# A change to a kernel

A Trainium2 kernel in raw Bass. Each change is traced through the code before it is run; then its result is given, and at the end why.

## The inputs

The reference program's inputs, by name, type and shape:

~~~text
x: float32 [12500, 128]
src: int32 [212500]
dst: int32 [212500]
edge_type_8: int32 [212500]
L0_gnn_w1: float32 [8, 128, 128]
L0_gnn_sl1: float32 [128, 128]
L0_gnn_b1: float32 [128]
L0_gnn_w2: float32 [8, 128, 128]
L0_gnn_sl2: float32 [128, 128]
L0_gnn_b2: float32 [128]
L1_gnn_W1: float32 [128, 128]
L1_gnn_b1: float32 [128]
L1_gnn_W2: float32 [128, 128]
L1_gnn_b2: float32 [128]
~~~

## The kernel

This version passes the check below. Parts that the changes do not touch are left out, as marked.

~~~python
import concourse.bass as bass
from concourse import mybir
from contextlib import ExitStack
F32 = mybir.dt.float32
I32 = mybir.dt.int32
BF16 = mybir.dt.bfloat16
U8 = mybir.dt.uint8
ALU = mybir.AluOpType
ACT = mybir.ActivationFunctionType
AX = mybir.AxisListType
P = 128
D = 128
N = 12500
E = 212500
NREL = 8
EPS = 1e-5
KG = 7
GN = 64
TN = 16
TK = TN * NREL
RING = 8
PAIR = 2
PR = RING // PAIR
PT = PAIR * KG
BUFS = 2
UN = RING * KG
TB = 119
NTB = 14
NT = TB * NTB
NG = NT // KG
IT = NG // RING
TILES = -(-E // P)
class Part:
    def __init__(self, at, tiles):
        self.at, self.tiles, self.groups = at, tiles, len(tiles)
        self.pairs = range(at, at + len(tiles) // PAIR)
    def of(self, h):
        return self.tiles[h - self.at * PAIR]
FULL = Part(0, [KG] * RING)
LEFT = Part(0, [min(KG, TILES - g * KG) for g in range(IT * RING, NG)])
LEFT_PARTS = [Part(0, LEFT.tiles[:PAIR]), Part(1, LEFT.tiles[PAIR:])]
ENDS = len(LEFT.pairs)
NGP = NG // PAIR
OFFS = 16
assert NT % KG == 0 and min(LEFT.tiles) > 0 and NG % PAIR == 0 and RING % PAIR == 0 and PR % BUFS == 0
assert LEFT.groups % PAIR == 0 and BUFS < ENDS < PR and PAIR == BUFS and PT <= OFFS
CH = 512
CB = CH // P
NCH = -(-N // CH)
LASTN = N - (NCH - 1) * CH
LASTB = -(-LASTN // P)
NB = (NCH - 1) * CB + LASTB
NPAD = NB * P
assert LASTB == 2
ACC = NPAD + GN
NODE_BITS = 5
NODES = 1 << NODE_BITS
COLS = GN // NODES + 1
SPOTS = COLS * NODES
DEG_COLS = NPAD // NODES
assert CH % NODES == 0 and NPAD % NODES == 0
DEG_PARTS = 4
DEG_ROWS = DEG_COLS // DEG_PARTS
assert DEG_COLS % DEG_PARTS == 0 and DEG_ROWS <= P
OWN = (UN - 2, UN - 1)
BY_SYNC, BY_ACT = range(2)
LIST = 16
LISTS = P // LIST
# ... lines 69 to 74 stand in the diff
TURN = PR - 1
assert LEFT_PARTS[1].at + len(LEFT_PARTS[1].pairs) == TURN and max(EARLY) <= PT + KG
class Chain:
    def __init__(self, eng, sem, base):
        self.eng, self.sem, self.base, self.n = eng, sem, base, 0
    def then(self, ins):
        ins.then_inc(self.sem, 1)
        self.n += 1
        self.eng.wait_ge(self.sem, self.base + self.n)
def gate(eng, passed):
    eng.sem_inc(passed, 1)
def bc_last(ap, n):
    return ap.unsqueeze(len(ap.shape)).broadcast_to([*ap.shape, n])
def build(nc, x, src, dst, rel, w1, sl1, b1, w2, sl2, b2, gw1, gb1, gw2, gb2, out):
    with ExitStack() as top:
        def sb(name, shape, dt=F32):
            return top.enter_context(nc.sbuf_tensor(name, shape, dt))
        def scratch(name, *shape):
            return nc.dram_tensor(name, shape, F32, kind="Internal").ap()
        x1_d, part_d, h_d = (scratch(n, NPAD, D) for n in ("x1_d", "part_d", "h_d"))
        dinv_d = scratch("dinv_d", NPAD)
        own_d = nc.dram_tensor("own_d", (IT + 1, len(OWN), P), I32, kind="Internal").ap()
        c = Shared()
        c.W = [sb("w1s", [P, NREL, D]), sb("w2s", [P, NREL, D])]
        c.SL = [sb("sl1s", [P, D]), sb("sl2s", [P, D])]
        c.B = [sb("b1s", [P, 1]), sb("b2s", [P, 1])]
        c.GW = [sb("gw1s", [P, D]), sb("gw2s", [P, D])]
        c.GB = [sb("gb1s", [P, 1]), sb("gb2s", [P, D])]
        c.ident = sb("ident", [P, P])
        c.zeros_bf = sb("zeros_bf", [P, P], BF16)
        c.zeros = c.zeros_bf[:, 0:1].broadcast_to([P, CH])
        c.one_bf = sb("one_bf", [P, 1], BF16)
        c.eps = sb("eps", [P, 1])
        c.src_i = sb("src_i", [P, NT + UN], I32)
        c.rows = sb("rows", [P, UN, D])
        c.idx = sb("idx", [P, UN], I32)
        c.node = sb("node", [P, NT])
        c.relf = sb("relf", [P, NT])
        c.lo_b = sb("lo_b", [P, NT])
        c.glo = sb("glo", [P, NG])
        c.key = sb("key", [P, NT])
        c.gs = sb("gs", [P, NG])
        c.off_i = sb("off_i", [1, NGP, OFFS], I32)
        c.gs_i = sb("gs_i", [1, NG], I32)
        c.gs8 = sb("gs8", [1, NG])
        c.list_i = [sb(f"list_i{o}", [1, P], I32) for o in range(len(OWN))]
        c.step_t, c.step_g, c.carry = sb("step_t", [P, 1]), sb("step_g", [P, 1]), sb("carry", [P, 1])
        c.found = sb("found", [NODES, DEG_COLS + COLS])
        c.deg = sb("deg", [DEG_ROWS, DEG_PARTS, NODES])
        c.dinv = sb("dinv", [P, NB])
        c.acc = sb("acc", [P, ACC])
        c.rounds_i = sb("rounds_i", [1, 2], I32)
        c.ends_i = sb("ends_i", [1, 1 + NCH], I32)
        c.top, c.own_d = top, own_d
        c.passed = top.enter_context(nc.semaphore("passed"))
        c.over = top.enter_context(nc.semaphore("over"))
        c.psum = [top.enter_context(nc.psum_tensor(f"bank{i}", [P, CH], F32)) for i in range(8)]
        c.iota = c.psum[IOTA_BANK][:, 0:TK]
        loads = [(c.W[0], w1.rearrange("r i o -> i r o")), (c.W[1], w2.rearrange("r i o -> i r o")),
                 (c.SL[0], sl1), (c.SL[1], sl2), (c.GW[0], gw1), (c.GW[1], gw2),
                 (c.B[0], b1.rearrange("(p a) -> p a", a=1)), (c.B[1], b2.rearrange("(p a) -> p a", a=1)),
                 (c.GB[0], gb1.rearrange("(p a) -> p a", a=1)), (c.GB[1], gb2.partition_broadcast(P))]
        c.early = early = Early(nc, top, c)
        last = Gathers(nc, top, c, "r3", h_d, 1, 2, 1, None)
        second = Gathers(nc, top, c, "r2", x1_d, 0, 1, PAIR, last)
        first = Gathers(nc, top, c, "r1", x, 0, 0, PAIR, second)
        with ExitStack() as ctx:
            prologue = Prologue(nc, ctx, c, early, Blocks(nc, ctx), (dst, src, rel), loads)
            tail = Tail1(nc, ctx, c, x, x1_d)
            one = relational_sum(nc, ctx, c, "r1", first, c.W[0], tail, prologue, None)
        with ExitStack() as ctx:
            tail = Tail2(nc, ctx, c, x, x1_d, part_d, h_d, dinv_d)
            two = relational_sum(nc, ctx, c, "r2", second, c.W[1], tail, None, early)
        with ExitStack() as ctx:
            tail = Tail3(nc, ctx, c, part_d, out)
# ... lines 150 to 187 left out
class Early:
    BATCH = CB
    def __init__(self, nc, top, c):
        def sb(name, shape, dt=F32):
            return top.enter_context(nc.sbuf_tensor(f"e_{name}", shape, dt))
# ... lines 193 to 195 left out
        self.chunk_in, self.spread, self.hot, self.found, self.fixed = (
            top.enter_context(nc.semaphore(f"e_{n}")) for n in ("chunk_in", "spread", "hot", "found", "fixed"))
# ... lines 198 to 213 left out
        batches, before = self.of(g)
# ... lines 215 to 236 left out
    def dve(self, dve, g):
        batches, before = self.of(g)
# ... lines 239 to 249 left out
        for b, tiles in enumerate(batches):
            dve.wait_ge(self.found, before + b + 1)
            for j, t in enumerate(tiles):
                if t % KG == 0 or j == 0:
                    dve.wait_ge(g.landed[t // KG], KG * 16)
# ... lines 255 to 261 left out
        batches, before = self.of(g)
# ... lines 263 to 265 left out
class Prologue:
    def __init__(self, nc, ctx, c, early, blocks, edges, loads):
        def sb(name, shape, dt=F32):
            return ctx.enter_context(nc.sbuf_tensor(f"p_{name}", shape, dt))
        def sem(name):
            return c.top.enter_context(nc.semaphore(f"p_{name}"))
        self.nc, self.c, self.early, self.blocks, self.edges, self.loads = nc, c, early, blocks, edges, loads
        w = NTB * P
        part = [c.acc[0:TB, i * w:(i + 1) * w] for i in range(6)]
# ... lines 275 to 278 left out
        self.own_i = sb("own_i", [IT, len(OWN), P], I32)
# ... lines 280 to 283 left out
        self.ilo, self.done, self.ends = sb("ilo", [P, IT]), sb("done", [P, IT]), sb("ends", [P, 1])
        self.iota_sb = sb("iota_sb", [P, TK])
        self.count, self.above = sb("count", [P, IT]), sb("above", [P, 1])
# ... lines 287 to 299 left out
        before = (NTB - 1) * TB
        of, r, done = self.edges[a], self.raw[a], self.raw_in[a]
# ... lines 302 to 307 left out
    def sync(self, sync):
# ... lines 309 to 313 left out
        sync.dma_start(self.own_i[:, :, :], self.edges[self.SRC][0:IT * UN * P].rearrange("(i u e) -> i u e", u=UN, e=P)[:, OWN[0]:UN, :]
                       ).then_inc(self.own_moved, 16)
        for to, of in self.loads:
            sync.dma_start(to[:], of).then_inc(self.weights_in, 16)
        sync.wait_ge(self.dve_cast, 3)
        sync.dma_start(self.c.own_d[0:IT], self.own_i[:, :, :]).then_inc(self.own_moved, 16)
        sync.dma_start(self.c.own_d[IT:IT + 1], self.own_i[0:1, :, :]).then_inc(self.own_moved, 16)
        sync.wait_ge(self.own_moved, 48)
        sync.wait_ge(self.ready, 1)
    def pool(self, pool):
# ... lines 324 to 328 left out
        pool.iota(self.count[:, :], [[1, IT]], base=1, channel_multiplier=0,
# ... lines 330 to 338 left out
    def pe(self, pe, idx_ready):
# ... lines 340 to 380 left out
        pe.transpose(c.psum[7][0:1, 0:P], self.ends[:, 0:1], c.ident[:, :]).then_inc(self.turned, 1)
# ... lines 382 to 405 left out
    def dve(self, dve, t, g):
# ... lines 407 to 437 left out
        ch.then(dve.tensor_reduce(self.ilo[:, :], c.glo[:, 0:IT * RING].rearrange("p (i h) -> p i h", h=RING), AX.X,
# ... lines 439 to 442 left out
        dve.tensor_reduce(self.ends[:, :], self.done[:, :], AX.X, ALU.max).then_inc(self.tiles, 1)
# ... lines 444 to 464 left out
        ch.then(dve.tensor_scalar(spi[:, 1:2], spi[:, 0:1], GN.bit_length() - 1, None, ALU.arith_shift_right))
# ... lines 466 to 473 left out
        for at, part in enumerate(LEFT_PARTS):
            first = IT * RING + part.at * PAIR
            ch.then(dve.tensor_reduce(sp[:, 6 + at:7 + at], c.glo[0:1, first:first + part.groups], AX.X, ALU.min))
# ... lines 477 to 484 left out
        dve.sem_inc(self.ready, 1)
# ... lines 486 to 490 left out
    gsb = bc_last(gs[:, :], KG)
    ch.then(dve.scalar_tensor_tensor(by_group(t2), gsb, float(GN - TN), by_group(start), ALU.add, ALU.min))
    ch.then(dve.tensor_scalar(c.gs8[:, :], gs[0:1, :], float(NREL), None, ALU.mult))
    by_pair = lambda ap: ap.rearrange("o (p j) -> o p j", j=PAIR)
    ch.then(dve.scalar_tensor_tensor(
        c.off_i[:, :, 0:PT].rearrange("o p (j k) -> o p j k", k=KG),
        t2[0:1, :].rearrange("o (p j k) -> o p j k", j=PAIR, k=KG), float(NREL),
        bc_last(by_pair(c.gs8[:, :]), KG), ALU.mult, ALU.subtract))
    ch.then(dve.tensor_scalar(c.gs_i[:, :], gs[0:1, :], float(NPAD), None, ALU.min))
    ch.then(dve.tensor_tensor(t2[:, :], c.node[:, :], t2[:, :], ALU.subtract))
def node_blocks(dve, c, ch, gs, b):
    ch.then(dve.tensor_copy(b.gs_low[:, :], gs[:, :]))
    ch.then(dve.tensor_scalar(b.gs_low[:, :], b.gs_low[:, :], NODES - 1, None, ALU.bitwise_and))
    ch.then(dve.tensor_copy(b.gs_block[:, :], b.gs_low[:, :]))
    ch.then(dve.tensor_tensor(b.gs_block[:, :], gs[:, :], b.gs_block[:, :], ALU.subtract))
    ch.then(dve.tensor_scalar(b.gb_i[:, :], b.gs_block[0:1, :], 1.0 / NODES, float(DEG_COLS), ALU.mult, ALU.min))
    ch.then(dve.tensor_tensor(by_group(b.spot), by_group(c.node), bc_last(b.gs_block[:, :], KG), ALU.subtract))
def windows(dve, c, ch, t, blocks):
    t1, t2 = t
    n = ch.n
    ch.then(dve.tensor_scalar(c.gs[:, :], c.glo[:, :], c.step_g[:, 0:1], None, ALU.add))
    if blocks:
        spot = blocks.spot
        node_blocks(dve, c, ch, c.gs, blocks)
        ch.then(dve.tensor_tensor(by_group(t1), by_group(c.node), bc_last(c.gs[:, :], KG), ALU.subtract))
        ch.then(dve.tensor_scalar(t2[:, :], t1[:, :], 0.0, None, ALU.is_ge))
        ch.then(dve.scalar_tensor_tensor(t2[:, :], t1[:, :], float(GN), t2[:, :], ALU.is_lt, ALU.mult))
        ch.then(dve.scalar_tensor_tensor(spot[:, :], spot[:, :], 1.0, t2[:, :], ALU.add, ALU.mult))
        ch.then(dve.tensor_scalar(c.carry[:, :], c.step_t[:, :], FAR, -1.0, ALU.mult, ALU.add))
        ch.then(dve.tensor_scalar(spot[:, :], spot[:, :], c.carry[:, 0:1], None, ALU.add))
    ch.then(dve.tensor_tensor(by_group(t1), by_group(c.lo_b), bc_last(c.gs[:, :], KG), ALU.max))
    ch.then(dve.tensor_scalar(t1[:, :], t1[:, :], c.step_t[:, 0:1], None, ALU.add))
    window_columns(dve, c, ch, c.gs, t1, t2)
    ch.then(dve.tensor_tensor(t1[:, :], c.node[:, :], t1[:, :], ALU.is_ge))
    ch.then(dve.scalar_tensor_tensor(t2[:, :], t2[:, :], float(NREL), c.relf[:, :], ALU.mult, ALU.add))
    ch.then(dve.scalar_tensor_tensor(t2[:, :], t2[:, :], 1.0, t1[:, :], ALU.add, ALU.mult))
    ch.then(dve.tensor_scalar(c.key[:, :], t2[:, :], -1.0, None, ALU.add))
    ch.then(dve.tensor_scalar(c.step_t[:, :], c.step_t[:, :], float(TN), None, ALU.add))
    ch.then(dve.tensor_scalar(c.carry[:, :], c.step_t[:, :], float(GN), float(GN), ALU.is_ge, ALU.mult))
    ch.then(dve.tensor_tensor(c.step_t[:, :], c.step_t[:, :], c.carry[:, :], ALU.subtract))
    ch.then(dve.tensor_tensor(c.step_g[:, :], c.step_g[:, :], c.carry[:, :], ALU.add))
    assert ch.n - n == window_steps(blocks)
def window_steps(blocks):
    return 28 if blocks else 16
FAR = 1048576.0
class Chunk:
    def __init__(self, q, k, m, s=0, b=CB):
        self.k, self.m, self.s, self.b, self.n = k, m, s, b, b * P
        self.last = s == 1
        self.i = q if self.last else q * (NCH - 1) + k
        self.free = m + 1 - s
        self.cols = bass.ds(k * CH, self.n)
        self.blocks = bass.ds(k * CB, b)
def last_two(q):
    m = q * NCH + (NCH - 2)
    return [Chunk(q, NCH - 2, m), Chunk(q, NCH - 1, m + 1, 1, LASTB)]
def passes_to(eng, c, k, iteration):
    since = eng.value_load(c.ends_i[0:1, bass.ds(k, 1)], min_val=0, max_val=IT)
    until = eng.value_load(c.ends_i[0:1, bass.ds(k + 1, 1)], min_val=0, max_val=IT)
    with eng.If(since < until):
        with eng.Fori(since, until) as i:
            iteration(i, FULL)
    eng.end_ifs()
def by_chunk(eng, c, q, iteration, early, late):
    def reach(k):
        passes_to(eng, c, k, iteration)
    early(eng, [Chunk(q, 0, q * NCH)])
    with eng.Fori(0, NCH - 2) as k:
        m = eng.snap(q * NCH + k)
        reach(k)
        late(eng, [Chunk(q, k, m)], [Chunk(q, k + 1, m + 1)])
    two = last_two(q)
    early(eng, two[1:])
    reach(NCH - 2)
    reach(NCH - 1)
# ... lines 566 to 571 stand in the diff
    tiles = part.of(h)
    return (tiles + 1) // 2 if part is not FULL and h >= (ENDS - 1) * PAIR else tiles
class Gathers:
    def __init__(self, nc, top, c, tag, table, which, turns, incs, then):
        def sem(name):
            return top.enter_context(nc.semaphore(f"{tag}_{name}"))
        self.c, self.table, self.which, self.incs = c, table, which, incs
        self.most = N // GN + 2 if which else 4 * (N // GN + 1) + 1
        self.turns, self.then = turns, then
        self.landed = [sem(f"landed{h}") for h in range(RING + PAIR)]
        assert [s.num - self.landed[0].num for s in self.landed] == list(range(RING + PAIR))
        self.own = [[sem(f"own{o}_{b}") for b in range(OWN_SEMS)] for o in range(len(OWN))]
        assert [s.num - self.landed[-1].num for own in self.own for s in own] == list(range(1, len(OWN) * OWN_SEMS + 1))
        self.list_in = [sem(f"list_in{o}") for o in range(len(OWN))]
        self.cleared = sem("cleared")
        self.idx_ready = sem("idx_ready")
        self.summed = sem("summed")
    def place(self, s):
        p, t = divmod(s, PT)
        return (p + self.turns * TURN) % PR * PT + t
    def start(self, pe):
        pe.sem_inc(self.summed, self.incs * PR)
    def pairs_summed(self, q, i, p):
        return q * (self.incs * NGP) + (i * (self.incs * PR) + self.incs * (p + 1))
    def cols(self, p):
        return self.c.idx[:, p * PT:(p + 1) * PT]
    def hand_over(self, act, rounds):
        act.wait_ge(self.idx_ready, rounds * ((IT + 1) * PR) + PR)
        act.sem_inc(self.then.idx_ready, PR)
    def begin(self, eng):
        if self.turns:
            eng.wait_ge(self.c.over, self.turns)
            gate(eng, self.c.passed)
    def take(self, act, p, q, i):
        act.wait_ge(self.idx_ready, (q * (IT + 1) + i - 1) * PR + p + 1)
        act.wait_ge(self.summed, self.pairs_summed(q, i, p))
        act.copy(self.cols(p), self.c.src_i[:, bass.ds(i * UN + p * PT, PT)]).then_inc(self.idx_ready, 1)
    def again(self, act, q):
        act.wait_ge(self.summed, q * (self.incs * NGP) + self.incs * (NGP + PR))
        for p in range(PR):
            self.take(act, p, q + 1, 0)
    def early(self, pool, rounds, stored):
        then, tiles = self.then, EARLY[self.then.turns]
        last, free = TURN, IT
        if tiles > PT:
            last, free = 0, IT + 1
        pool.wait_ge(self.summed, rounds * (self.incs * NGP) + self.incs * (free * PR + last + 1 - NGP))
        pool.wait_ge(stored, rounds * NCH)
        gate(pool, self.c.passed)
        for t in range(tiles):
            pool.indirect_dma_start(
                out=self.c.rows[:, then.place(t), :], out_offset=None, in_=then.table[0:HEAD, :],
# ... lines 624 to 630 stand in the diff
                pool.wait_ge(self.idx_ready, (q * (IT + 1) + i) * PR + p + 1)
                gate(pool, self.c.passed)
# ... lines 633 to 648 stand in the diff
        for own in self.own[BY_ACT]:
            pool.sem_inc(own, 1)
        one_round(0, EARLY[self.turns])
        if ready is not None:
            pool.wait_ge(ready, 1)
            gate(pool, self.c.passed)
        rounds = rounds_of(pool, self.c, self.which, self.most)
        with pool.If(rounds > 1):
            with pool.Fori(1, rounds) as q:
                pool.wait_ge(self.summed, q * (self.incs * NGP) + self.incs * PR)
                gate(pool, self.c.passed)
                landed = range(self.landed[0].num, self.landed[0].num + len(self.landed))
                pool.dma_reset(landed)
                pool.sem_clear(range(self.landed[0].num, self.own[-1][-1].num + 1))
                pool.sem_inc(self.cleared, 1)
                for own in self.own[BY_ACT]:
                    pool.sem_inc(own, 1)
                one_round(q)
        pool.end_ifs()
        if self.then is not None:
            self.early(pool, rounds, stored)
    def fetch_list(self, eng, o, i):
        eng.dma_start(self.c.list_i[o][0:1, :], self.c.own_d[bass.ds(i, 1), o, :]).then_inc(self.list_in[o], 16)
    def own_free(self, eng, o, q, i):
        eng.wait_ge(self.summed, self.pairs_summed(q, i, OWN[o] // PT))
        self.list_there(eng, o, q, i)
        gate(eng, self.c.passed)
    def list_there(self, eng, o, q, i):
        eng.wait_ge(self.list_in[o], q * (IT * 16) + i * 16 + 16 * (1 - o))
    def load_own(self, nc, eng, o, lists):
        c = self.c
        to, table = c.rows[:, self.place(OWN[o]), :].bitcast(U8), self.table.bitcast(U8).rearrange("n b -> (n b)")
        for first in [n * LIST for n in lists]:
            _, starts = nc.values_load_multi_w_load_instructions(
                c.list_i[o][0:1, first:first + LIST], engines=bass.OrderedEngineSet([eng.engine]),
                min_val=0, max_val=(N - 1) * ROW, skip_runtime_bounds_check_because="nodes of the graph")
            for row, start in enumerate(starts, first):
                eng.dma_start(to[row:row + 1, :], table[bass.ds(start, ROW)].unsqueeze(0)
                              ).then_inc(self.own[o][row // (P // OWN_SEMS)], 16)
    def wait_rows(self, pe, part, h, i, k):
        tiles, half = part.of(h), halves(part, h)
        assert OWN == (UN - 2, UN - 1)
# ... lines 691 to 697 stand in the diff
                for own in self.own[by]:
                    pe.wait_ge(own, i * rows + rows)
            elif by == BY_ACT:
                for own in self.own[by]:
                    pe.wait_ge(own, i * rows + 1)
        elif k == 0:
            pe.wait_ge(self.landed[h], (i * KG + half) * 16)
        elif k == half:
            pe.wait_ge(self.landed[RING + h % PAIR], (tiles - half) * 16)
def relational_sum(nc, ctx, c, tag, g, W, tail, prologue, early):
    def sb(name, shape, dt=F32):
        return ctx.enter_context(nc.sbuf_tensor(f"{tag}_{name}", shape, dt))
    def sem(name):
        return c.top.enter_context(nc.semaphore(f"{tag}_{name}"))
    most, summed = g.most, g.summed
    S = sb("S", [P, BUFS, PT, TK])
    agg = sb("agg", [P, RING, GN, NREL])
    t = [S[:, :, :, :].rearrange("p b k n -> p (b k n)")[:, 0:NT],
           agg[:, :, :, :].rearrange("p h n r -> p (h n r)")[:, 0:NT]]
    counts = prologue is not None
    hot = sb("hot", [P, BUFS, PT, SPOTS], BF16) if counts else None
    placed = sb("placed", [P, BUFS, PAIR, SPOTS], BF16) if counts else None
    hot_ready = sem("hot_ready")
    agg_out = sem("agg_out")
    mixed = sem("mixed")
    added = sem("added")
    counted = sem("counted")
    tallied = sem("tallied")
    steps, table_steps = sem("steps"), sem("table_steps")
    zeroed, zeros = prologue.zeroed if prologue else sem("zeroed"), 2
    agg_ps, mix_ps, cnt_ps = c.psum[0:2], c.psum[2], c.psum[5][0:NODES, 0:PAIR * COLS]
    NIT = IT + ENDS
    blocks = prologue and prologue.blocks
    def sync(sync):
        g.begin(sync)
        if prologue:
            prologue.sync(sync)
        else:
            early.sync(sync, g)
        tail.start_sync(sync)
        rows_and_chunks(nc, sync, c, g, tail, rounds_of(sync, c, 0, most))
        sync.sem_inc(c.over, 1)
    def scalar(act):
        g.begin(act)
        if prologue:
            prologue.act(act)
        tail.start_act(act)
        if early:
            early.zero(act, g, zeroed)
        rounds = rounds_of(act, c, 0, most)
        with act.Fori(0, rounds) as q:
            def iteration(i, part):
                if part is FULL:
                    indices_and_own(nc, act, g, q, i)
            by_chunk(act, c, q, iteration, tail.act_early, tail.act_late)
            g.list_there(act, BY_ACT, q, IT)
            g.again(act, q)
        tail.end_act(act, rounds)
        g.hand_over(act, rounds)
    def gpsimd(pool):
        if prologue:
            prologue.pool(pool)
        g.run(pool, prologue and prologue.ready, tail.stored)
    def tensor(pe):
        g.begin(pe)
        g.start(pe)
        pe.sem_inc(mixed, 1)
        tail.start_pe(pe)
        if prologue:
            prologue.pe(pe, g.idx_ready)
        else:
            early.pe(pe, g)
        rounds = rounds_of(pe, c, 0, most)
        with pe.Fori(0, rounds) as q:
            pe.wait_ge(hot_ready, q * NGP + 1)
            pe.wait_ge(g.cleared, q + 1)
            gate(pe, c.passed)
            def iteration(i, part):
                n = pe.snap(q * NG + i * RING)
                np = pe.snap(q * NGP + i * PR)
                def mix(at, h0, groups):
                    pe.wait_ge(agg_out, n + (h0 + groups + BUFS))
                    pe.wait_ge(added, q * NIT + i + (at + 1))
                    for r in range(NREL):
                        mm = pe.matmul(mix_ps[:, 0:groups * GN], W[:, r, :], agg[:, h0:h0 + groups, :, r],
                                       start=(r == 0), stop=(r == NREL - 1))
                    mm.then_inc(mixed, 1)
                for p in part.pairs:
                    pb = p % BUFS
                    _, offs = nc.values_load_multi_w_load_instructions(
                        c.off_i[0:1, bass.ds(i * PR + p, 1), :], engines=bass.OrderedEngineSet([pe.engine]),
                        min_val=0, max_val=(GN - TN) * NREL, skip_runtime_bounds_check_because="clamped on the chip")
                    for j in range(PAIR):
                        h = p * PAIR + j
                        pe.wait_ge(agg_out, n + (h + 1))
                        pe.matmul(agg_ps[j][:, :], c.zeros_bf[:, :], c.zeros, start=True, stop=False,
                                  skip_group_check=True)
                        if j == 0:
                            pe.wait_ge(hot_ready, np + (p + 1))
                            if counts:
                                pe.wait_ge(tallied, np + (p + 1))
                                for of in range(PAIR):
                                    for b in range(COLS):
                                        at = of * COLS + b
                                        mm = pe.matmul(cnt_ps[:, at:at + 1],
                                                       placed[:, pb, of, b * NODES:(b + 1) * NODES], c.one_bf[:, :],
                                                       start=True, stop=True)
                                mm.then_inc(counted, 1)
                        tiles = part.of(h)
                        for k in range(tiles):
                            g.wait_rows(pe, part, h, i, k)
                            mm = pe.matmul(agg_ps[j][:, bass.ds(offs[j * KG + k], TK)], c.rows[:, g.place(h * KG + k), :],
                                           S[:, pb, j * KG + k, :], start=False, stop=(k == tiles - 1),
                                           skip_group_check=True)
                        mm.then_inc(summed, 1)
                    if part is not FULL:
                        mix(p, p * PAIR, PAIR)
                if part is FULL:
                    mix(0, 0, RING)
            by_chunk(pe, c, q, iteration, tail.pe_early, tail.pe_late)
    def vector(dve):
        g.begin(dve)
        dve.sem_inc(added, 1)
        dve.sem_inc(agg_out, BUFS)
        dve.sem_inc(tallied, 1)
# ... lines 823 to 828 left out
        with dve.If(rounds > 1):
# ... lines 830 to 833 left out
        dve.end_ifs()
        def one_hot(p, q, i, ch):
            b = p % BUFS
            at = bass.ds(i * UN + p * PT, PT)
            dve.wait_ge(summed, g.pairs_summed(q, i, p - BUFS + PR))
            if counts:
                ch.then(dve.tensor_tensor(hot[:, b, :, :], spots.unsqueeze(1).broadcast_to([P, PT, SPOTS]),
                                          bc_last(blocks.spot[:, at], SPOTS), ALU.is_equal))
                with nc.allow_low_precision("counts of at most KG"):
                    dve.tensor_reduce(placed[:, b, :, :], hot[:, b, :, :].rearrange("p (j k) n -> p j n k", k=KG), AX.X,
                                      ALU.add)
            dve.tensor_tensor(S[:, b, :, :], c.iota[:, :].unsqueeze(1).broadcast_to([P, PT, TK]),
                              bc_last(c.key[:, at], TK), ALU.is_equal).then_inc(hot_ready, 1)
        spots = c.iota[:, 0:SPOTS]
        first_steps = BUFS if counts else 0
        def ahead(part, p):
            return part is FULL or p + BUFS < ENDS
        def part_steps(part):
            adds = part.groups - 1 if part is FULL else len(part.pairs) * (PAIR - 1)
            return (len(part.pairs) + sum(ahead(part, p) for p in part.pairs) if counts else 0) + adds
        left_steps = [part_steps(part) for part in LEFT_PARTS]
        round_steps = first_steps + IT * part_steps(FULL) + sum(left_steps)
        with dve.Fori(0, rounds) as q:
            with dve.If(rounds > 1):
                windows(dve, c, Chain(dve, table_steps, q * window_steps(blocks) + 2), t, blocks)
                gate(dve, c.passed)
            dve.end_ifs()
            ch = Chain(dve, steps, q * round_steps)
            for p in range(BUFS):
                one_hot(p, q, 0, ch)
            dve.wait_ge(zeroed, zeros)
            gate(dve, c.passed)
            def iteration(i, part):
                np = dve.snap(q * NGP + i * PR)
                before = left_steps[0] if part is LEFT_PARTS[1] else 0
                ch = Chain(dve, steps, q * round_steps + (i * part_steps(FULL) + (first_steps + before)))
                def load(table, most):
                    _, values = nc.values_load_multi_w_load_instructions(
                        table[0:1, bass.ds(i * RING + part.at * PAIR, part.groups)],
                        engines=bass.OrderedEngineSet([dve.engine]),
                        min_val=0, max_val=most, skip_runtime_bounds_check_because="clamped on the chip")
                    return values
                def add(at, starts):
                    dve.wait_ge(mixed, q * NIT + i + (at + 2))
                    for j, start in enumerate(starts):
                        window = c.acc[:, bass.ds(start, GN)]
                        ins = dve.tensor_tensor(window, window, mix_ps[:, j * GN:(j + 1) * GN], ALU.add)
                        if j < len(starts) - 1:
                            ch.then(ins)
                    ins.then_inc(added, 1)
                    dve.wait_ge(added, q * NIT + i + (at + 2))
                blocks_at = load(blocks.gb_i, DEG_COLS) if counts else None
                starts = load(c.gs_i, NPAD) if part is not FULL else None
                n = dve.snap(q * NG + i * RING)
                dve.wait_ge(mixed, q * NIT + i + 1)
                for p in part.pairs:
                    first = (p - part.at) * PAIR
                    for h in range(p * PAIR, (p + 1) * PAIR):
                        dve.wait_ge(summed, n + (h + 1 + RING))
                        dve.tensor_copy(agg[:, h, :, :], agg_ps[h % BUFS][:, :].rearrange("p (n r) -> p n r", r=NREL)
                                        ).then_inc(agg_out, 1)
                    if counts:
                        dve.wait_ge(counted, np + (p + 1))
                        for j in range(PAIR):
                            window = c.found[:, bass.ds(blocks_at[first + j], COLS)]
                            ins = dve.tensor_tensor(window, window, cnt_ps[:, j * COLS:(j + 1) * COLS], ALU.add)
                            if j < PAIR - 1:
                                ch.then(ins)
                        ins.then_inc(tallied, 1)
                    if ahead(part, p):
                        one_hot((p + BUFS) % PR, q, i + (p + BUFS) // PR, ch)
                    if part is not FULL:
                        add(p, starts[first:first + PAIR])
                if part is FULL:
                    add(0, load(c.gs_i, NPAD))
                gate(dve, c.passed)
                assert ch.n == part_steps(part)
            by_chunk(dve, c, q, iteration, tail.dve_early, tail.dve_late)
# ... lines 912 to 933 stand in the diff
    def sb(name, shape, dt=F32):
        return ctx.enter_context(nc.sbuf_tensor(f"{tag}_{name}", shape, dt))
    def sem(name):
        return c.top.enter_context(nc.semaphore(f"{tag}_{name}"))
    most, summed = g.most, g.summed
    S = sb("S", [P, BUFS, PT, GN])
    hot_ready = sem("hot_ready")
    added = sem("added")
    steps, table_steps, zeroed = sem("steps"), sem("table_steps"), sem("zeroed")
    sum_ps = c.psum[0:2]
    def sync(sync):
        g.begin(sync)
        early.sync(sync, g)
        tail.start_sync(sync)
        rows_and_chunks(nc, sync, c, g, tail, rounds_of(sync, c, 1, most))
    def scalar(act):
        g.begin(act)
        early.zero(act, g, zeroed)
        rounds = rounds_of(act, c, 1, most)
        with act.Fori(0, rounds) as q:
            def iteration(i, part):
                if part is FULL:
                    indices_and_own(nc, act, g, q, i)
            by_chunk(act, c, q, iteration, tail.act_early, tail.act_late)
            g.list_there(act, BY_ACT, q, IT)
            g.again(act, q)
        tail.end_act(act, rounds)
    def gpsimd(pool):
        g.run(pool, None, None)
    def tensor(pe):
        g.begin(pe)
        g.start(pe)
        early.pe(pe, g)
        rounds = rounds_of(pe, c, 1, most)
        with pe.Fori(0, rounds) as q:
            pe.wait_ge(g.cleared, q + 1)
            gate(pe, c.passed)
            def iteration(i, part):
                np = pe.snap(q * NGP + i * PR)
                for p in part.pairs:
                    b = p % BUFS
                    pe.wait_ge(added, np + (p + 1))
                    pe.wait_ge(hot_ready, np + (p + 1))
                    for j in range(PAIR):
                        h = p * PAIR + j
                        tiles = part.of(h)
                        for k in range(tiles):
                            g.wait_rows(pe, part, h, i, k)
                            mm = pe.matmul(sum_ps[b][:, j * GN:(j + 1) * GN], c.rows[:, g.place(h * KG + k), :],
                                           S[:, b, j * KG + k, :], start=(k == 0), stop=(k == tiles - 1))
                    mm.then_inc(summed, 1)
            by_chunk(pe, c, q, iteration, tail.pe_early, tail.pe_late)
    def vector(dve):
        g.begin(dve)
        dve.sem_inc(added, BUFS)
        tail.start_dve(dve)
        early.dve(dve, g)
        dve.memset(c.step_g[:, :], 0.0).then_inc(table_steps, 1)
        dve.wait_ge(table_steps, 1)
        rounds = rounds_of(dve, c, 1, most)
        def one_hot(p, q, i):
            dve.wait_ge(summed, g.pairs_summed(q, i, p - BUFS + PR))
            dve.tensor_tensor(
                S[:, p % BUFS, :, :], c.iota[:, 0:GN].unsqueeze(1).broadcast_to([P, PT, GN]),
                bc_last(c.key[:, bass.ds(i * UN + p * PT, PT)], GN), ALU.is_equal).then_inc(hot_ready, 1)
        per_table = 4
        with dve.Fori(0, rounds) as q:
            ch = Chain(dve, table_steps, q * per_table + 1)
            ch.then(dve.tensor_scalar(c.gs[:, :], c.glo[:, :], c.step_g[:, 0:1], None, ALU.add))
            ch.then(dve.tensor_scalar(c.gs_i[:, :], c.gs[0:1, :], float(NPAD), None, ALU.min))
            ch.then(dve.tensor_tensor(by_group(c.key), by_group(c.node), bc_last(c.gs[:, :], KG), ALU.subtract))
            ch.then(dve.tensor_scalar(c.step_g[:, :], c.step_g[:, :], float(GN), None, ALU.add))
            assert ch.n == per_table
            for p in range(BUFS):
                one_hot(p, q, 0)
            dve.wait_ge(zeroed, 2)
            gate(dve, c.passed)
            def iteration(i, part):
                np = dve.snap(q * NGP + i * PR)
                ch = Chain(dve, steps, np * (PAIR - 1) + part.at * (PAIR - 1))
                _, starts = nc.values_load_multi_w_load_instructions(
                    c.gs_i[0:1, bass.ds(i * RING + part.at * PAIR, part.groups)], engines=bass.OrderedEngineSet([dve.engine]),
                    min_val=0, max_val=NPAD, skip_runtime_bounds_check_because="clamped on the chip")
                for p in part.pairs:
                    dve.wait_ge(summed, np + (p + 1 + PR))
                    for j in range(PAIR):
                        window = c.acc[:, bass.ds(starts[(p - part.at) * PAIR + j], GN)]
                        ins = dve.tensor_tensor(window, window, sum_ps[p % BUFS][:, j * GN:(j + 1) * GN], ALU.add)
                        if j < PAIR - 1:
                            ch.then(ins)
                    ins.then_inc(added, 1)
                    dve.wait_ge(added, np + (p + 1 + BUFS))
                    if part is FULL or p + BUFS < ENDS:
                        one_hot((p + BUFS) % PR, q, i + (p + BUFS) // PR)
                gate(dve, c.passed)
            by_chunk(dve, c, q, iteration, tail.dve_early, tail.dve_late)
# ... lines 1030 to 1038 left out
def load_rows(eng, to, table, ch, landed):
    if table.shape[0] == N:
        of, to = rows_of_all(table, to, ch)
        eng.dma_start(to, of).then_inc(landed, 16)
    else:
        eng.dma_start(to[:, :, :], rows(table, ch)).then_inc(landed, 16)
def rows_in(ch, tables=1):
    return (ch.i + 1) * (16 * tables)
def rows_and_chunks(nc, sync, c, g, tail, rounds):
    with sync.Fori(0, rounds) as q:
# ... lines 1049 to 1063 left out
        with sync.Fori(1, NCH - 2) as k:
# ... lines 1065 to 1094 left out
class Sets:
# ... lines 1096 to 1105 left out
    def sem(self, name):
        return self.c.top.enter_context(self.nc.semaphore(f"{self.tag}_{name}"))
    def sems(self, name):
        return [self.sem(f"{name}{s}") for s in range(2)]
class Tail1:
# ... lines 1111 to 1123 left out
    def start_sync(self, sync):
        sync.sem_inc(self.x_turned, 1)
        sync.sem_inc(self.stored, 1)
# ... lines 1127 to 1135 left out
    def settle(self, sync, ch):
        sync.wait_ge(self.out, ch.m * 16 + 16)
        sync.sem_inc(self.stored, 1)
# ... lines 1139 to 1162 left out
    def start_dve(self, dve):
        dve.sem_inc(self.y_done, 1)
# ... lines 1165 to 1182 left out
class Tail2:
# ... lines 1184 to 1205 left out
    def start_sync(self, sync):
        sync.sem_inc(self.x_turned, 1)
        sync.sem_inc(self.res_done, 1)
        sync.sem_inc(self.stored, 1)
# ... lines 1210 to 1230 left out
    def settle(self, sync, ch):
        sync.wait_ge(self.out, ch.m * 32 + 32)
        sync.sem_inc(self.stored, 1)
# ... lines 1234 to 1283 left out
    def start_dve(self, dve):
        dve.sem_inc(self.p_done, 1)
# ... lines 1286 to 1295 left out
    def dve_late(self, dve, chunks, ahead):
# ... lines 1297 to 1308 left out
        for ch in chunks:
            dve.wait_ge(self.res_done, ch.m + 2)
            stats(dve, steps, c.passed, self.rr[ch.s], self.st[ch.s], self.mv[ch.s], ch.b)
            dve.sem_inc(self.var_done, 1)
        for ch in chunks:
# ... lines 1314 to 1316 left out
            dve.sem_inc(self.z_done, 1)
# ... lines 1318 to 1340 left out
class Tail3:
# ... lines 1342 to 1352 left out
    def start_sync(self, sync):
        sync.sem_inc(self.r_done, 1)
        sync.sem_inc(self.stored, 1)
# ... lines 1356 to 1363 left out
        to, of = rows_of_all(self.result, o, ch)
        sync.dma_start(to, of).then_inc(self.out, 16)
    def settle(self, sync, ch):
        sync.wait_ge(self.out, ch.m * 16 + 16)
        sync.sem_inc(self.stored, 1)
# ... lines 1369 to 1392 left out
    def dve_late(self, dve, chunks, ahead):
# ... lines 1394 to 1404 left out
        for ch in chunks:
            dve.wait_ge(self.r_done, ch.m + 2)
            stats(dve, steps, c.passed, self.rr[ch.s], self.st[ch.s], self.mv[ch.s], ch.b)
            dve.sem_inc(self.var_done, 1)
        for ch in chunks:
# ... lines 1410 to 1413 left out
            dve.sem_inc(self.o_done, 1)
# ... lines 1415 to 1446 left out
~~~

## The check

Each version is built for the chip and then run in the instruction-level simulator with its race detector on. The run must end, and the outputs must be finite and agree with the reference within bounds. A version can fail by a data race, a semaphore race, a deadlock, NaN or inf, wrong values, a read of memory that it has not written, or a refusal by the build. The simulator fills memory that was never written with NaN and refuses most reads of bytes that still belong to an earlier tile. The race detector takes semaphore waits and drains, with what follows from them, as order. Queue order serves between TensorE's matmuls and transposes, except in the row-tile case below; on another engine it does not order a compute instruction's write after an earlier compute instruction's read, whatever the distance. It also counts as data races, when nothing orders them, two engines on one PSUM bank and 32-partition quadrant, reads included; two matmuls from different row tiles of one tiling mode into one bank and quadrant; and two Pool instructions in which different Q7 cores both read or both write the same 16 partitions, the cores being counted from each operand's start partition. A wait on an engine's compute instruction covers its earlier compute instructions. Most reads of SBUF or PSUM bytes last written under another tensor's name are refused, padding included.

## Change 1, to the kernel above

~~~diff
--- before.py
+++ after.py
@@ -69,6 +69,8 @@
 AT_ONCE = (3, 3, 1)
 OWN_SEMS = 2
 ROW = 4 * D
+ENDING_BITS = (IT - 1).bit_length()
+ENDING = 1 << ENDING_BITS
 IOTA_BANK = 3
 HEAD = (NCH - 1) * CH
 EARLY = [0, PT, PT + KG]
@@ -566,6 +568,8 @@
     for part, chunk in zip(LEFT_PARTS, two):
         iteration(IT, part)
         late(eng, [chunk], [])
+def ends_of(i):
+    return (i + (ENDING - (IT - 1))) >> ENDING_BITS
 def rounds_of(eng, c, which, most):
     return eng.value_load(c.rounds_i[0:1, which:which + 1], min_val=1, max_val=most)
 def halves(part, h):
@@ -624,7 +628,7 @@
                 in_offset=bass.IndirectOffsetOnAxis(ap=self.c.early.idx[:, t:t + 1], axis=0)
             ).then_inc(then.landed[t // KG], 16)
     def run(self, pool, ready, stored):
-        def iteration(q, i, part, skip=0, first=False):
+        def iteration(q, i, part, skip=0, others=()):
             for p in part.pairs:
                 if (p + 1) * PT <= skip:
                     continue
@@ -633,16 +637,17 @@
                 for h in range(p * PAIR, (p + 1) * PAIR):
                     for k in range(part.of(h)):
                         s, slot = h * KG + k, h if k < halves(part, h) else RING + h % PAIR
-                        if s < skip or (part is FULL and s in (OWN[:BY_ACT] if first else OWN)):
+                        if s < skip or (part is FULL and s in others):
                             continue
                         pool.indirect_dma_start(
                             out=self.c.rows[:, self.place(s), :], out_offset=None, in_=self.table[:, :],
                             in_offset=bass.IndirectOffsetOnAxis(ap=self.c.idx[:, s:s + 1], axis=0)
                         ).then_inc(self.landed[slot], 16)
         def one_round(q, skip=0):
-            iteration(q, 0, FULL, skip, first=True)
-            with pool.Fori(1, IT) as i:
-                iteration(q, i, FULL)
+            iteration(q, 0, FULL, skip, OWN[:BY_ACT])
+            with pool.Fori(1, IT - 1) as i:
+                iteration(q, i, FULL, others=OWN)
+            iteration(q, IT - 1, FULL, others=OWN[:BY_ACT])
             iteration(q, IT, LEFT)
         self.begin(pool)
         pool.sem_inc(self.cleared, 1)
@@ -691,7 +696,7 @@
         if part is FULL and h == RING - 1:
             gathered = KG - len(OWN)
             if k == 0:
-                pe.wait_ge(self.landed[h], i * (gathered * 16) + (gathered + 1) * 16)
+                pe.wait_ge(self.landed[h], i * (gathered * 16) + ends_of(i) * 16 + (gathered + 1) * 16)
             by = k - gathered
             rows = P // OWN_SEMS * 16
             if by == BY_SYNC:
@@ -912,22 +917,27 @@
         tail.end_dve(dve)
     return Programs(sync, scalar, gpsimd, tensor, vector)
 def indices_and_own(nc, act, g, q, i):
+    ends = ends_of(i)
     at_once = AT_ONCE[g.turns]
     own = range(at_once, LISTS)
-    with act.If(i > 0):
+    with act.If(i > ends * IT):
         g.load_own(nc, act, BY_ACT, own[:-4])
     act.end_ifs()
     for p in range(PR):
         g.take(act, p, q, i + 1)
         if p < PR // 2:
-            with act.If(i > 0):
+            with act.If(i > ends * IT):
                 g.load_own(nc, act, BY_ACT, own[-4:][2 * p:2 * p + 2])
             act.end_ifs()
         if p == PR // 2:
             g.fetch_list(act, BY_ACT, i + 1)
-    with act.If(i < IT - 1):
+    with act.If(i < IT - 2):
         g.own_free(act, BY_ACT, q, i + 1)
         g.load_own(nc, act, BY_ACT, range(at_once))
+    act.end_ifs()
+    with act.If(i > IT - 2):
+        for own in g.own[BY_ACT]:
+            act.sem_inc(own, P // OWN_SEMS * 16)
     act.end_ifs()
 def plain_sum(nc, ctx, c, g, tail, early):
     tag = "r3"
~~~

### Trace

1. Hunks, in order.
- Constants: `ENDING_BITS = (IT - 1).bit_length()` and `ENDING`, host integers.
- `ends_of(i)`: an index expression.
- `run`'s `iteration`: `first` becomes `others`, choosing which of slots 54 and 55 of `c.rows` Pool leaves out.
- `one_round`: the loop stops at IT - 2, and iteration IT - 1 is unrolled with `OWN[:BY_ACT]`. This touches `landed[7]`, `c.idx` column 55 and `c.rows` at `place(55)`.
- `wait_rows`: the `landed[h]` threshold for h = 7 gains `ends_of(i) * 16`.
- `indices_and_own`: the load conditions change, the look-ahead load stops one iteration sooner, and `act.sem_inc(own, P // OWN_SEMS * 16)` is new. This touches `own[BY_ACT]`, `list_i[1]` and `list_in[1]`.

2. Constants. NT = 119 * 14 = 1666, NG = 238, IT = 29, PR = 4, PT = 14, UN = 56. OWN = (54, 55), BY_SYNC = 0 and BY_ACT = 1, so `OWN[:BY_ACT]` is (54,). ENDING_BITS = (28).bit_length() = 5 and ENDING = 32. Then `ends_of(i)` = (i + 4) >> 5. It gives 0 for i = 0, 0 for i = 14, 0 for i = 27 (31 >> 5), 1 for i = 28, and 1 for 29. The expression is right over the full range. Whether a register expression accepts `>>` is the builder's matter, and the Trainium skill does not say.

3. Does Pool's count on `landed[7]` match the new threshold? Group 7 holds slots 49 to 55. At i = 0 Pool leaves out only 54, giving 6 gathers, or 96. PE waits for 0 + 0 + 96. At i = 14 the total is 96 + 14 * 80 = 1216, and PE waits for 14 * 80 + 0 + 96 = 1216. At i = 28 the total is 96 + 27 * 80 + 96 = 2352. PE waits for 28 * 80 + 16 + 96 = 2352. LEFT has groups 0 to 5 only, so it never reaches `landed[7]`. The counts agree exactly.

4. Is Pool's new write to `place(55)` at i = 28 ordered after the use of those bytes at i = 27? ACT's row DMAs for i = 27 end in `own[1]`. PE waits for 27 * 1024 + 1 there before matmul k = 6, and the matmul precedes `summed`. `take(act, 3, q, 28)` waits on `summed` before incrementing `idx_ready`, and Pool waits for `(q * (IT + 1) + i) * PR + p + 1`. That chain orders both the write after the read and the write after the write. Column 55 of `c.idx` is filled by the `act.copy` of 14 columns in `take`.

5. ACT's loads, trip by trip.
- i = 0: `i > ends * IT` is 0 > 0, so nothing is loaded for 0. At the end 0 < 27 loads the first lists for iteration 1.
- i = 1: 1 > 0 loads the remaining lists, completing 1024 per semaphore (64 rows of 16). At the end it starts iteration 2.
- i = 26: 26 < 27 starts iteration 27.
- i = 27: 27 > 0 finishes iteration 27. 27 < 27 is false, and `i > IT - 2`, 27 > 27, is false too.
- i = 28: 28 > 29 is false, so nothing is loaded. 28 > 27 is true, so the new increment of 1024 is reached at the end of the body.

So before the new increment `own[1]` holds Pool's 1 plus 27 * 1024 = 27649. With it the total is 28673, which equals the final PE threshold. The total is right; the place remains to be checked.

6. Can PE at i = 28 get past slot 55 before ACT adds that 1024? PE in pair 3, h = 7, k = 6 has by = 6 - 5 = 1 and runs `pe.wait_ge(own, i * rows + 1)`, which is 28 * 1024 + 1 = 28673. Only 27649 is there. No printed line other than `load_own` and the two kinds of `sem_inc` raises `own[BY_ACT]`. The body of `rows_and_chunks` is left out in part; the old totals (1 + 28 * 1024) already met this threshold exactly without a share from it.

ACT's increment comes after `for p in range(PR): g.take(act, p, q, i + 1)`. For p = 3 and i + 1 = 29, `take` runs `act.wait_ge(self.summed, self.pairs_summed(q, i, p))`. In r1, incs = 2, so at q = 0 this is 29 * 8 + 2 * 4 = 240. `start` gave 8, iterations 0 to 27 give 28 * 8 = 224, and groups 0 to 6 of iteration 28 give 7, making 239. The last one comes from `mm.then_inc(summed, 1)` after k = 6 of group 7, which is exactly the matmul behind PE's wait.

PE therefore waits for ACT's increment, and ACT waits for PE's sum. LEFT matmuls lie behind the same PE wait, so nothing else can raise `summed`. The cycle closes in the first round of r1 on every schedule.

7. The removed look-ahead at i = 27 also took away `own_free(act, BY_ACT, q, 28)` and with it the wait on `list_in[1]`. `fetch_list(act, BY_ACT, 28)` is issued at i = 27, p = 2, and `fetch_list(act, BY_ACT, 29)` at i = 28, p = 2, both into `list_i[1]`. Between them no printed wait covers `list_in[1]`; the next is `list_there(act, BY_ACT, q, IT)` after the chunks. The Trainium skill's DMA page says that DMAs on one queue are not ordered in completion, so this is a write over a write without an order. It is issued just before `take` p = 3 blocks. In time the two are a whole iteration apart, and whether the detector counts two DMAs of one queue here is not settled by the printed lines.

8. Remaining place: the final count of `list_in[1]` stays 29 * 16 per round, since `fetch_list` is still unconditional, so `list_there` at IT would be met. Pool's clear of the semaphores for a later round is never reached.

9. Weighing. Two faults stand. The circular wait of step 6 is certain: PE at 28673 against 27649, ACT at 240 against 239. The two unordered fetches of step 7 could be reported slightly sooner as a data race, if the detector does not take the shared queue as order. The certain one ranks first: the forecast is a hang in iteration 28 of the first relational sum, with a data race as the second candidate.

Verdict before the run: it deadlocks (chance of passing: 3 in 100).

### Result

The version failed with a data race.

~~~text
RaceCondition: Single-core race (core 0)
WRITE(list_i1) without proper synchronization with prior op WRITE(list_i1) that updates r1_list_in1 to 448, but this WRITE only waited on r1_list_in1 >= 432. Both are SDMA packets (numbered per (queue, engine) ring, over the whole run, in the order their producers registered them): prior is packets on HWDGE queue of Activation (qActDynamicHW) engines 0 (#3486 on engine 0); current is packets on HWDGE queue of Activation (qActDynamicHW) engines 0 (#3487 on engine 0): same ring (engine 0), but no packet from #3486 up to (not including) #3487 carries DMB or WB, and a bit on the later packet itsel [cut]
Prior Instruction I-6213 : ACT DMACopy out=[dt.int32@list_i1_set:[[128, 1], [1, 128]], R64[Activation_bcreg0_lo:Activation_bcreg0_hi]] in=[dt.int32@own_d_set:R[Activation_tmp_6211][[128, 1], [1, 128]], R64[Activation_bcreg0_lo:Activation_bcreg0_hi]] queue=qActDynamicHW mode=Copy oob_is_err=True cce_op=AluOpType.bypass single_packet=False ant_dge_precooked=True  update:S[r1_list_in1]+=16
Current Instruction I-6754 : ACT DMACopy out=[dt.int32@list_i1_set:[[128, 1], [1, 128]], R64[Activation_bcreg0_lo:Activation_bcreg0_hi]] in=[dt.int32@own_d_set:R[Activation_tmp_6752][[128, 1], [1, 128]], R64[Activation_bcreg0_lo:Activation_bcreg0_hi]] queue=qActDynamicHW mode=Copy oob_is_err=True cce_op=AluOpType.bypass single_packet=False ant_dge_precooked=True  update:S[r1_list_in1]+=16
~~~

## Trying a fix

Step 7 found it: `r1_list_in1` 448 is the fetch for list 28, and 432 is the wait in `own_free(act, BY_ACT, q, 27)`. The message is cut. Step 6 found the circular wait behind it, so `own_free` and the increment must both precede the `take` calls at i = 28.

~~~diff
--- before.py
+++ after.py
@@ -919,4 +919,9 @@
 def indices_and_own(nc, act, g, q, i):
     ends = ends_of(i)
+    with act.If(i > IT - 2):
+        g.own_free(act, BY_ACT, q, i)
+        for rows_in_sem in g.own[BY_ACT]:
+            act.sem_inc(rows_in_sem, P // OWN_SEMS * 16)
+    act.end_ifs()
     at_once = AT_ONCE[g.turns]
     own = range(at_once, LISTS)
@@ -935,8 +940,4 @@
         g.own_free(act, BY_ACT, q, i + 1)
         g.load_own(nc, act, BY_ACT, range(at_once))
-    act.end_ifs()
-    with act.If(i > IT - 2):
-        for own in g.own[BY_ACT]:
-            act.sem_inc(own, P // OWN_SEMS * 16)
     act.end_ifs()
 def plain_sum(nc, ctx, c, g, tail, early):
~~~

At i = 28 `own_free` waits for `list_in[1]` at 448 before the fetch of list 29, and for `summed` at 232, all of iteration 27. So the 1024 comes after PE's wait for 27649 and lifts the count to 28673 before `take` needs 240. The risk is an earlier increment counted for iteration 27, which the 232 excludes, or a hidden fault at Pool's gather of slot 55. ACT's left-out chunk work now precedes the increment, as it preceded the old loads. Chance of passing: 86 in 100.

The patched version passed the check.

The run confirms the patch, though it was not run on a chip; neither half was run alone. It cures the fault, keeping the whole change. "must both precede the `take` calls" is false: `list_there` need only precede `fetch_list` at p = 2, the increment only the `take` for p = 3. Iteration 27's last `take` already waited for 232, so `own_free` repeats that. The counts 232 and 240 are r1's, first round. "as it preceded the old loads" holds only in part: `load_own` with `range(at_once)` for iteration 28 ran at the end of i = 27, so chunk work between the two iterations came before the remaining loads only. That work is left out, so that it holds up nothing here rests on the run.

## Why change 1 failed

On one ring, queue order does not put a write after an earlier write; the message shows that. The order that a kernel author can add is a wait on the first DMA's semaphore, as the Trainium skill's DMA page states. Before the change, `own_free` at the end of i = 27 supplied it through `list_there`.

The hazard kind is real on a chip, but this overwrite is harmless by the code: ACT never loads rows from lists 28 and 29.

The trace in hindsight. Step 9 went wrong. It ranked "The certain one ranks first" and made the race conditional on whether "the detector does not take the shared queue as order". Step 7 had the exact pair, but left the rule open. The check names semaphore waits and drains as order and grants queue order expressly only between TensorE instructions. The race was as certain as the hang.

The order of events was there too: the fetch follows `take` for p = 2, which needs `summed` at 29 * 8 + 6 = 238, while 239 is reached. ACT blocks only afterwards, at 240. So the race comes first.

The circular wait of step 6 recounts correctly, but no run shows it. By the code, the failing version would still hang on a chip (not run) through its late `act.sem_inc(own, ...)`. The patched version does not have that wait, since it increments before the takes.

To carry over. When a change stops a look-ahead one trip sooner, check whether its guard also held the only wait between two DMAs into one buffer; queue order does not replace it. With two certain faults, rank them by which is reached first.
